# A change to a kernel

A Trainium2 kernel in Tile for eight cores. Each change is traced through the code before it is run; then its result is given, and at the end why.

## The inputs

From the reference program:

~~~python
kernel_name = 'mk_adj_resnorm_d4_adj_r2_861291'
~~~

The reference program's inputs, by name, type and shape, before any split over the cores:

~~~text
x: bfloat16 [8, 1024, 128]
adj: bfloat16 [8, 1024, 1024]
L0_gnn_weight: bfloat16 [256, 128]
L0_gnn_bias: bfloat16 [128]
L1_gnn_w_se: bfloat16 [3, 128]
L1_gnn_b_se: bfloat16 [3]
L1_gnn_conv1_w: bfloat16 [128, 128, 1]
L1_gnn_bn1_g: bfloat16 [128]
L1_gnn_bn1_b: bfloat16 [128]
L1_gnn_bn1_m: bfloat16 [128]
L1_gnn_bn1_v: bfloat16 [128]
L1_gnn_conv2_w: bfloat16 [128, 128, 17]
L1_gnn_bn2_g: bfloat16 [128]
L1_gnn_bn2_b: bfloat16 [128]
L1_gnn_bn2_m: bfloat16 [128]
L1_gnn_bn2_v: bfloat16 [128]
L1_gnn_w_msg: bfloat16 [128, 128]
L1_gnn_b_msg: bfloat16 [128]
L1_gnn_w_ih: bfloat16 [384, 256]
L1_gnn_b_ih: bfloat16 [384]
L1_gnn_w_hh: bfloat16 [384, 128]
L1_gnn_b_hh: bfloat16 [384]
L2_gnn_W_proj: bfloat16 [128, 128]
L2_gnn_a_w: bfloat16 [1, 65]
L2_gnn_bias: bfloat16 [128]
L3_gnn_W: bfloat16 [128, 128]
L3_gnn_conv_w: bfloat16 [4]
L3_gnn_conv_b: bfloat16 [1]
~~~

## The kernel

This version passes the check below.

~~~python
import concourse.tile as tile
from concourse import bass, mybir
from concourse.libnrt import PhysicalAddress, get_dma_mask_from_physical, logical_to_physical_core_id
from concourse.masks import make_identity
F32 = mybir.dt.float32
BF = mybir.dt.bfloat16
ALU = mybir.AluOpType
ACT = mybir.ActivationFunctionType
LN_EPS = 1e-5
T = 8
GUARD = 512
P = 128
N = 1024
def input_shard_spec():
    graph = ("core_a", "core_b", "hbm")
    return {"x": (graph, None, None), "adj": (graph, None, None)}
def kernel(tc: tile.TileContext, ins: dict, outs: list) -> None:
    nc = tc.nc
    with (
        tc.sbuf_pool(name="sb", bufs=1) as sb,
        tc.sbuf_pool(name="wk", bufs=3) as wk,
        tc.sbuf_pool(name="rows", bufs=14) as rows,
        tc.psum_pool(name="pbig", bufs=3) as pbig,
        tc.psum_pool(name="pacc", bufs=2) as pacc,
        nc.allow_non_contiguous_dma(reason="small weight vectors"),
    ):
        build(nc, tc, ins, outs, sb, wk, rows, pbig, pacc)
def build(nc, tc, ins, outs, sb, wk, rows, pbig, pacc):
    ins = {k: v[:] for k, v in ins.items()}
    V, S, G, PE = nc.vector, nc.scalar, nc.gpsimd, nc.tensor
    order = {mybir.EngineType.PE, mybir.EngineType.Activation, mybir.EngineType.DVE, mybir.EngineType.Pool,
             mybir.EngineType.SP}
    mine = sb.tile([P, T, P], BF, name="mine")
    every = sb.tile([P, 8, T, P], BF, name="every")
    outv = outs[0][:].rearrange("r (p t) d -> r p t d", t=T)
    pieces = [(0, 2), (2, 4), (4, 6), (6, 8)]
    with tc.collective(replica_groups=[list(range(8))], shared_outs=[every[:]], sems=len(pieces)) as cc:
        with tc.manual_schedule(engines=order):
            compute(nc, tc, ins, sb, wk, rows, pbig, pacc, mine)
        for arm in tc.SwitchCoreId([mybir.EngineType.Pool, mybir.EngineType.SP], n=128):
            rank = arm.logical % 8
            base = arm.logical - rank
            def phys(r, arm=arm, base=base):
                return logical_to_physical_core_id(base + r, arm.node_id_4, trn_type="TRN2")
            dst = phys(0)
            if rank:
                pa = PhysicalAddress.from_phys(dst, node_id=arm.node_id_4)
                for k, (lo, hi) in enumerate(pieces):
                    cc.remote_dma(every[:, rank, lo:hi, :], mine[:, lo:hi, :], remote_sem=cc.sems[k], pid=pa.pnc,
                                  routing_id=pa.rid,
                                  dma_engine_mask=get_dma_mask_from_physical(phys(rank), dst))
            else:
                cc.wait_entry_barrier(synchronizes=[every[:]])
                for lo in (0, 4):
                    nc.gpsimd.dma_start(out=outv[0, :, lo:lo + 4, :], in_=mine[:, lo:lo + 4, :])
                inc = sum(bin(get_dma_mask_from_physical(phys(r), dst)).count("1") for r in range(1, 8))
                for k, (lo, hi) in enumerate(pieces):
                    cc.wait_inc(cc.sems[k], inc, acquire=[every[:, :, lo:hi, :]])
                    nc.sync.dma_start(out=outv[1:8, :, lo:hi, :].rearrange("r p t d -> p r (t d)"),
                                      in_=every[:, 1:8, lo:hi, :].rearrange("p r t d -> p r (t d)"))
def compute(nc, tc, ins, sb, wk, rows, pbig, pacc, mine):
    V, S, G, PE = nc.vector, nc.scalar, nc.gpsimd, nc.tensor
    def big():
        return pbig.tile([P, 1024], F32, name="big")
    def acc():
        return pacc.tile([P, 512], F32, name="acc")
    def blk(i):
        return slice(i * P, (i + 1) * P)
    def half(k):
        return slice(512 * k, 512 * k + 512)
    def mm(o, l, r, start=True, stop=True):
        PE.matmul(o, l, r, start=start, stop=stop, skip_group_check=not start)
    LNEXP = "natural_log_exp_and_others"
    S.preload_act_table_set(LNEXP)
    ones = sb.tile([P, P], BF, name="ones")
    V.memset(ones[:], 1.0)
    ps = big()
    for k in range(26):
        mm(ps[:, blk(k % 8)], ones[:], ones[:])
    ident = sb.tile([P, P], BF, name="ident")
    make_identity(nc, ident[:])
    xs = sb.tile([P, T, P], BF, name="xs")
    adjA = sb.tile([P, T, N], BF, name="adjA")
    adj = [adjA[:, t, :] for t in range(T)]
    adjv = ins["adj"][0].rearrange("(p t) m -> t p m", t=T)
    w0 = sb.tile([P, 2, P], BF, name="w0")
    nc.scalar.dma_start(out=xs[:], in_=ins["x"][0].rearrange("(p t) d -> p t d", t=T))
    nc.scalar.dma_start(out=w0[:], in_=ins["L0_gnn_weight"].rearrange("(a p) f -> p a f", p=P))
    for t in range(T):
        nc.sync.dma_start(out=adj[t], in_=adjv[t])
    b0 = sb.tile([P, 129], BF, name="b0")
    G.memset(b0[:], 0.0)
    nc.gpsimd.dma_start(out=b0[0:1, 0:P], in_=ins["L0_gnn_bias"].unsqueeze(0))
    mhalf = sb.tile([P, T], F32, name="mhalf")
    G.memset(mhalf[:], -0.5)
    xw = sb.tile([P, T, 129], BF, name="xw")
    G.memset(xw[:, :, 128:129], 1.0)
    awc = sb.tile([P, 3], BF, name="awc")
    aw = ins["L2_gnn_a_w"]
    nc.scalar.dma_start(out=awc[:, 2:3], in_=aw[0:1, 64:65].to_broadcast([P, 1]))
    vrows = sb.tile([8, P], BF, name="vrows")
    for i, nm in enumerate(["bn1_g", "bn2_g", "bn1_v", "bn2_v", "bn1_m", "bn2_m", "bn1_b", "bn2_b"]):
        nc.gpsimd.dma_start(out=vrows[i:i + 1, :], in_=ins["L1_gnn_" + nm].unsqueeze(0))
    h1 = sb.tile([P, N + 16], BF, name="h1")
    G.memset(h1[:, 0:8], 0.0)
    G.memset(h1[:, N + 8:N + 16], 0.0)
    bm = sb.tile([P, P], BF, name="bm")
    bg = sb.tile([P, 512], BF, name="bg")
    BD = sb.tile([P, 8], BF, name="BD")
    for b_ in (bm, bg, BD):
        G.memset(b_[:], 0.0)
    def load(name, shape, src):
        t_ = sb.tile(shape, BF, name=name)
        nc.sync.dma_start(out=t_[:], in_=src)
        return t_
    conv2 = sb.tile([P, P * 17], BF, name="conv2", tag="conv2")
    nc.sync.dma_start(out=conv2[:], in_=ins["L1_gnn_conv2_w"].rearrange("o i k -> o (i k)"))
    conv1 = load("conv1", [P, P], ins["L1_gnn_conv1_w"].rearrange("o i k -> o (i k)"))
    wse = load("wse", [3, P], ins["L1_gnn_w_se"])
    wmsg = load("wmsg", [P, P], ins["L1_gnn_w_msg"])
    wih = load("wih", [P, 3, 256], ins["L1_gnn_w_ih"].rearrange("(a p) k -> p a k", p=P))
    whh = load("whh", [P, 3, P], ins["L1_gnn_w_hh"].rearrange("(a p) k -> p a k", p=P))
    wproj = load("wproj", [P, P], ins["L2_gnn_W_proj"])
    w3 = load("w3", [P, P], ins["L3_gnn_W"])
    nc.sync.dma_start(out=bm[0:1, :], in_=ins["L1_gnn_b_msg"].unsqueeze(0))
    nc.sync.dma_start(out=bg[0:1, 0:384], in_=ins["L1_gnn_b_ih"].unsqueeze(0))
    nc.sync.dma_start(out=bg[1:2, 0:256], in_=ins["L1_gnn_b_hh"][0:256].unsqueeze(0))
    nc.sync.dma_start(out=bg[1:2, 384:512], in_=ins["L1_gnn_b_hh"][256:384].unsqueeze(0))
    for h in range(4):
        nc.sync.dma_start(out=awc[32 * h:32 * h + 32, 0:2], in_=aw[0, 0:64].rearrange("(k d) -> d k", d=32))
    cw = sb.tile([P, 5], BF, name="cw")
    nc.sync.dma_start(out=cw[:, 0:4], in_=ins["L3_gnn_conv_w"].unsqueeze(0).to_broadcast([P, 4]))
    nc.sync.dma_start(out=cw[:, 4:5], in_=ins["L3_gnn_conv_b"].unsqueeze(0).to_broadcast([P, 1]))
    b2 = load("b2", [P, P], ins["L2_gnn_bias"].unsqueeze(0).to_broadcast([P, P]))
    wcol = sb.tile([P, 2], F32, name="wcol")
    E1 = [sb.tile([P, N], BF, name=f"E1_{t}") for t in range(T)]
    E2 = [sb.tile([P, N], BF, name=f"E2_{t}") for t in range(T)]
    epst = sb.tile([P, 1], F32, name="epst")
    G.memset(epst[:], LN_EPS)
    def ln_rstd(y, eps, st, pool=False, late=False, nb=True):
        k = st.shape[1]
        mv = wk.tile([P, k, 2], F32, name=f"mv{k}")
        rs = wk.tile([P, k], F32, name=f"rs{k}")
        for i in range(k):
            V.bn_aggr(out=mv[:, i, :], in_=st[:, i])
        nbs = []
        def root():
            S.activation(out=rs[:], in_=mv[:, :, 1], func=ACT.Ln, bias=epst[:] if isinstance(eps, float) else 0.0)
            S.activation(out=rs[:], in_=rs[:], func=ACT.Exp, scale=-0.5)
        if late and not isinstance(eps, float):
            V.tensor_tensor(out=mv[:, :, 1], in0=mv[:, :, 1], in1=eps, op=ALU.add)
        elif late:
            pass
        elif pool:
            G.tensor_scalar(out=rs[:], in0=mv[:, :, 1], scalar1=1.0, scalar2=eps, op0=ALU.mult, op1=ALU.add)
            G.tensor_tensor(out=rs[:], in0=rs[:], in1=mhalf[:, 0:k], op=ALU.pow)
            if nb:
                nbs.append(wk.tile([P, k], F32, name=f"nb{k}"))
                G.tensor_scalar(out=nbs[0][:], in0=mv[:, :, 0], scalar1=-1.0, scalar2=0.0, op0=ALU.mult, op1=ALU.add)
                G.tensor_tensor(out=nbs[0][:], in0=nbs[0][:], in1=rs[:], op=ALU.mult)
        else:
            assert eps == LN_EPS
            root()
        def row(i):
            return y[i] if isinstance(y, list) else y[:, i, :]
        def apply(i, out, act=False):
            if act:
                if not nbs:
                    nbs.append(wk.tile([P, k], F32, name=f"nb{k}"))
                    V.scalar_tensor_tensor(out=nbs[0][:], in0=mv[:, :, 0], scalar=-1.0, in1=rs[:], op0=ALU.mult,
                                           op1=ALU.mult)
                S.activation(out=out, in_=row(i), func=ACT.Identity, scale=rs[:, i:i + 1],
                             bias=nbs[0][:, i:i + 1])
            else:
                V.tensor_scalar(out=out, in0=row(i), scalar1=mv[:, i, 0:1], scalar2=rs[:, i:i + 1],
                                op0=ALU.subtract, op1=ALU.mult)
        return (root, apply) if late else apply
    def layernorm(y, k, eps, pool=False, late=False):
        st = wk.tile([P, k, 6], F32, name=f"st{k}")
        for i in range(k):
            V.bn_stats(out=st[:, i, :], in_=y[:, i, :])
        return ln_rstd(y, eps, st, pool, late)
    sel = sb.tile([3, P], BF, name="sel")
    G.memset(sel[:], 0.0)
    i3 = ident[0:3, 0:3].unsqueeze(1)
    G.tensor_scalar(out=sel[:, 0:18].rearrange("p (a b) -> p a b", b=3), in0=i3.broadcast_to([3, 6, 3]),
                    scalar1=-2.0, scalar2=1.0, op0=ALU.mult, op1=ALU.mult)
    for c, n in ((32, 6), (64, 3), (105, 3)):
        G.tensor_copy(out=sel[:, c:c + 3 * n].rearrange("p (a b) -> p a b", b=3), in_=i3.broadcast_to([3, n, 3]))
    crow = sb.tile([1, 3, P], BF, name="crow")
    G.memset(crow[:], 0.0)
    for k, c, n in ((0, 6, 6), (0, 15, 3), (0, 35, 3), (0, 41, 6), (0, 67, 6), (0, 108, 6),
                    (1, 15, 3), (1, 44, 3), (1, 70, 3), (1, 111, 3)):
        G.memset(crow[:, k, c:c + n], -1.0)
    G.memset(crow[:, 2, 73:82], 1.0)
    G.memset(crow[:, 2, 96:105], 1.0)
    perm = sb.tile([P, P], BF, name="perm")
    G.memset(perm[:], 0.0)
    G.tensor_copy(out=perm[:, 0:32], in_=ident[:, 32:64])
    G.tensor_copy(out=perm[:, 64:96], in_=ident[:, 96:128])
    identh = sb.tile([P, P], BF, name="identh")
    ident3 = sb.tile([P, P], BF, name="ident3")
    G.tensor_scalar(out=identh[:], in0=ident[:], scalar1=0.5, scalar2=0.0, op0=ALU.mult, op1=ALU.add)
    G.tensor_scalar(out=ident3[:], in0=ident[:], scalar1=3.0, scalar2=0.0, op0=ALU.mult, op1=ALU.add)
    xT = sb.tile([P, N], BF, name="xT")
    ps = big()
    pb = ps[:].bitcast(BF)
    for t in range(T):
        PE.transpose(pb[:, blk(t)], xs[:, t, :], ident[:])
    V.tensor_copy(out=xT[:, half(0)], in_=pb[:, half(0)])
    V.tensor_copy(out=xT[:, half(1)], in_=pb[:, half(1)])
    edge = [(E1, t) for t in range(T)] + [(E2, t) for t in range(T)]
    exd = {}
    VMUL = (11, 13, 15)
    done = {"mask": 0, "exp": 0, "mul": 0}
    def esrc(n):
        dst, t = edge[n]
        return adj[t] if dst is E1 else AT[:, t, :]
    def do_mask(n):
        for _ in range(n):
            k = done["mask"]
            if k == 16:
                return
            done["mask"] += 1
            dst, t = edge[k]
            V.tensor_scalar(out=dst[t][:], in0=esrc(k), scalar1=1e-5, scalar2=None, op0=ALU.is_gt)
    def do_exp(n):
        for _ in range(n):
            k = done["exp"]
            if k == 16:
                return
            done["exp"] += 1
            exd[k] = rows.tile([P, N], BF, name="row")
            dst, t = edge[k]
            col = 0 if dst is E1 else 1
            S.activation(out=exd[k][:], in_=esrc(k), func=ACT.Exp, scale=wcol[:, col:col + 1])
    def do_mul(n):
        for _ in range(n):
            k = done["mul"]
            if k == 16:
                return
            if done["mask"] <= k:
                do_mask(1)
            assert done["exp"] > k
            done["mul"] += 1
            dst, t = edge[k]
            (V if k in VMUL else G).tensor_tensor(out=dst[t][:], in0=dst[t][:], in1=exd[k][:], op=ALU.mult)
    AT = sb.tile([P, T, N], BF, name="AT")
    x1 = sb.tile([P, T, P], BF, name="x1")
    rsum = sb.tile([P, T], F32, name="rsum")
    rinv = sb.tile([P, T], F32, name="rinv")
    def a_trans(t):
        ps = big()
        pb = ps[:, 0:512].bitcast(BF).rearrange("p (m n) -> p m n", m=T)
        src = adj[t].rearrange("p (q m) -> p m q", m=T)
        for m in range(T):
            PE.transpose(pb[:, m, :], src[:, m, :], ident[:])
        (S.copy if t in (3, 5, 7) else V.tensor_copy)(out=AT[:, :, blk(t)], in_=pb)
    l0 = {}
    def l0_mm(t):
        tp, k = divmod(t, 2)
        if k == 0:
            l0[tp] = acc()
        o = l0[tp][:, 129 * k:129 * k + 129]
        mm(o, ones[:], b0[:])
        PE.matmul(o[:, 0:P], xT[:, blk(t)], w0[:, 0, :], start=False, stop=True, skip_group_check=True)
        for m in range(T):
            mm(o, AT[:, m, blk(t)], xw[:, m, :], start=False)
    def l0_ew(tp):
        av = l0[tp][:, 0:258].rearrange("p (k f) -> p k f", k=2)
        y = wk.tile([P, 2, P], F32, name="y")
        V.scalar_tensor_tensor(out=y[:], in0=av[:, :, 0:P], scalar=0.0, in1=xs[:, 2 * tp:2 * tp + 2, :],
                               op0=ALU.max, op1=ALU.add)
        V.tensor_scalar(out=rsum[:, 2 * tp:2 * tp + 2], in0=av[:, :, P], scalar1=1e-9, scalar2=None, op0=ALU.add)
        roots[tp], aps[tp] = layernorm(y, 2, LN_EPS, late=True)
    def x1_out(tp):
        for k in range(2):
            aps[tp](k, x1[:, 2 * tp + k, :])
    roots, aps = {}, {}
    bnc = sb.tile([P, 8], F32, name="bnc")
    bsc = sb.tile([P, 2], F32, name="bsc")
    bsh = sb.tile([P, 2], F32, name="bsh")
    c2s = sb.tile([P, P * 17], BF, name="c2s", tag="c2s")
    c2v = c2s[:].rearrange("o (i k) -> o i k", k=17)
    def bn_cols():
        ps = big()
        pb = ps[:].bitcast(BF)
        PE.transpose(pb[:, 0:8], vrows[:], ident[0:8, 0:8])
        V.tensor_copy(out=bnc[:], in_=pb[:, 0:8])
        G.tensor_scalar(out=bsc[:], in0=bnc[:, 2:4], scalar1=1.0, scalar2=1e-5, op0=ALU.mult, op1=ALU.add)
        G.tensor_tensor(out=bsc[:], in0=bsc[:], in1=mhalf[:, 0:2], op=ALU.pow)
        G.tensor_tensor(out=bsc[:], in0=bsc[:], in1=bnc[:, 0:2], op=ALU.mult)
        G.tensor_tensor(out=bsh[:], in0=bsc[:], in1=bnc[:, 4:6], op=ALU.mult)
        G.tensor_tensor(out=bsh[:], in0=bnc[:, 6:8], in1=bsh[:], op=ALU.subtract)
        G.tensor_scalar(out=c2s[:], in0=conv2[:], scalar1=bsc[:, 1:2], scalar2=1.0, op0=ALU.mult, op1=ALU.mult)
        for h in range(4):
            hs = slice(32 * h, 32 * h + 32)
            G.tensor_copy(out=BD[hs, h:h + 1], in_=awc[hs, 0:1])
            G.tensor_copy(out=BD[hs, 4 + h:5 + h], in_=awc[hs, 1:2])
    a_trans(0)
    ps = big()
    for t in range(T):
        mm(ps[:, blk(t)], xT[:, blk(t)], w0[:, 1, :])
    V.tensor_copy(out=xw[:, 0:4, 0:P], in_=ps[:, half(0)].rearrange("p (t f) -> p t f", f=P))
    S.copy(out=xw[:, 4:8, 0:P], in_=ps[:, half(1)].rearrange("p (t f) -> p t f", f=P))
    a_trans(1)
    a_trans(2)
    V.tensor_copy(out=wcol[:, 0:1], in_=awc[:, 2:3])
    V.tensor_scalar(out=wcol[:, 1:2], in0=awc[:, 2:3], scalar1=0.2, scalar2=None, op0=ALU.mult)
    l0_mm(0)
    do_exp(1)
    a_trans(3)
    do_exp(2)
    l0_mm(1)
    do_mask(2)
    a_trans(4)
    l0_mm(2)
    l0_ew(0)
    a_trans(5)
    roots[0]()
    do_exp(1)
    l0_mm(3)
    bn_cols()
    do_mul(2)
    a_trans(6)
    x1_out(0)
    l0_ew(1)
    l0_mm(4)
    a_trans(7)
    roots[1]()
    l0_mm(5)
    l0_ew(2)
    x1_out(1)
    l0_mm(6)
    l0_mm(7)
    l0_ew(3)
    ps = big()
    pb = ps[:].bitcast(BF)
    srcs = [conv1[:], wmsg[:]] + [wih[:, a, 128 * k:128 * k + 128] for k in range(2) for a in range(3)] + \
        [whh[:, a, :] for a in range(3)] + [wproj[:], w3[:]]
    for i, s_ in enumerate(srcs):
        PE.transpose(pb[:, blk(i)], s_, ident[:])
    wT = sb.tile([P, 13, P], BF, name="wT")
    roots[2]()
    S.copy(out=wT[:, 0:2, :], in_=pb[:, 0:256].rearrange("p (a f) -> p a f", f=P))
    S.copy(out=wT[:, 2:13, :], in_=pb[:, 256:13 * P].rearrange("p (a f) -> p a f", f=P))
    wcv1, wmsT, wi0, wi1, wh, w3T = (wT[:, 0, :], wT[:, 1, :], wT[:, 2:5, :], wT[:, 5:8, :], wT[:, 8:11, :],
                                     wT[:, 12, :])
    x1_out(2)
    roots[3]()
    ps = big()
    for k in range(3):
        mm(ps[:, k:k + 1], crow[:, k, :], ones[0:1, 0:1])
    mm(ps[:, 128:256], wse[:], sel[:])
    lev = sb.tile([P, 3], F32, name="lev")
    wrep = sb.tile([P, P], BF, name="wrep")
    S.copy(out=lev[:], in_=ps[:, 0:3])
    S.copy(out=wrep[:], in_=ps[:, 128:256])
    c2T = sb.tile([P, 17, P], BF, name="c2T")
    def taps(lo, hi, copy):
        ps = big()
        pb = ps[:].bitcast(BF)
        for k in range(lo, hi):
            PE.transpose(pb[:, blk(k - lo)], c2v[:, :, k], ident[:])
        copy(out=c2T[:, lo:hi, :], in_=pb[:, 0:(hi - lo) * P].rearrange("p (a f) -> p a f", f=P))
    x1T = sb.tile([P, N], BF, name="x1T")
    h1v = h1[:, 8:N + 8].rearrange("c (p t) -> c t p", t=T)
    def x1t(k):
        ps = acc()
        pb = ps[:].bitcast(BF)
        for t in range(4):
            PE.transpose(pb[:, blk(t)], x1[:, 4 * k + t, :], ident[:])
        V.tensor_copy(out=x1T[:, half(k)], in_=pb[:, 0:512])
    s32 = sb.tile([P, N], F32, name="s32", tag="f32a")
    def h1_out(lo, hi):
        S.activation(out=h1v[:, :, lo:hi], in_=pc[:].rearrange("c (t p) -> c t p", t=T)[:, :, lo:hi], func=ACT.Relu,
                     bias=bsh[:, 0:1], scale=bsc[:, 0:1])
    def square(k):
        S.activation(out=s32[64:128, half(k)], in_=pd[64:128, half(k)], func=ACT.Square, bias=lev[64:128, 2:3])
    taps(0, 9, S.copy)
    do_exp(1)
    x1_out(3)
    x1t(0)
    x1t(1)
    do_mask(2)
    do_mul(2)
    pc, pd = big(), big()
    for k in range(2):
        mm(pd[:, half(k)], wrep[:], x1T[:, half(k)])
        mm(pc[:, half(k)], wcv1, x1T[:, half(k)])
    taps(9, 17, V.tensor_copy)
    h1_out(0, 66)
    h1_out(66, 128)
    square(0)
    square(1)
    do_exp(1)
    do_mask(2)
    do_mul(1)
    V.tensor_copy(out=s32[0:64, :], in_=pd[0:64, :])
    sH = sb.tile([P, N], BF, name="sH")
    dL = sb.tile([P, N], BF, name="dL")
    dR = sb.tile([P, N], BF, name="dR")
    V.tensor_copy(out=sH[:], in_=s32[:])
    V.scalar_tensor_tensor(out=s32[:], in0=sH[:], scalar=lev[:, 0:1], in1=s32[:], op0=ALU.mult, op1=ALU.add)
    V.tensor_copy(out=sH[:], in_=s32[:])
    V.scalar_tensor_tensor(out=dL[:], in0=sH[:], scalar=lev[:, 1:2], in1=s32[:], op0=ALU.mult, op1=ALU.add)
    V.reciprocal(out=rinv[:], in_=rsum[:])
    msg = sb.tile([P, T, P], BF, name="msg")
    def message(k):
        ps = acc()
        mm(ps[:], ones[:], bm[:].unsqueeze(1).broadcast_to([P, 4, P]))
        for t in range(4):
            mm(ps[:, blk(t)], x1T[:, blk(4 * k + t)], wmsT, start=False)
        S.activation(out=msg[:, 4 * k:4 * k + 4, :], in_=ps[:].rearrange("p (t d) -> p t d", t=4), func=ACT.Relu)
    WV = sb.tile([P, 136], BF, name="WV")
    def proj_weights():
        ps = acc()
        mm(ps[:, 0:8], wproj[:], BD[:])
        G.tensor_copy(out=WV[:, 0:P], in_=wT[:, 11, :])
        V.tensor_copy(out=WV[:, P:136], in_=ps[:, 0:8])
    nmT = sb.tile([P, N], BF, name="nmT")
    ag = []
    kms = {}
    dps = {}
    def dist(m, tile=None):
        ps = dps[m] = tile or big()
        for k in range(2):
            mm(ps[:, half(k)], dL[:, blk(m)], dR[:, half(k)])
        km = rows.tile([P, N], BF, name="row")
        S.activation(out=km[:], in_=ps[:], func=ACT.Exp, scale=-1.0)
        V.tensor_tensor(out=km[:], in0=km[:], in1=AT[:, m, :], op=ALU.mult)
        kms[m] = km
    def nmp(m):
        for k in range(2):
            PE.matmul(ag[k][:], msg[:, m, :], kms[m][:, half(k)], start=(m == 0), stop=(m == T - 1))
    S.preload_act_table_set("exp_and_others")
    xcT = sb.tile([P, N], BF, name="xcT")
    x1q = x1T[:].rearrange("c (t p) -> c p t", t=T)
    do_exp(2)
    for k in range(2):
        o = big()[:, 0:512]
        for j in range(17):
            PE.matmul(o, c2T[:, j, :], h1[:, 512 * k + j:512 * k + j + 512], start=(j == 0), stop=False)
            if k == 0 and j == 8:
                message(0)
            if k == 0 and j == 15:
                message(1)
                do_exp(1)
            if k == 1 and j == 14:
                proj_weights()
            if k == 1 and j == 3:
                ps2 = big()
                for kk in range(2):
                    mm(ps2[:, half(kk)], perm[:], dL[:, half(kk)])
                V.tensor_copy(out=dR[:], in_=ps2[:])
                do_mask(6)
                do_exp(2)
                do_mul(2)
            if k == 1 and j == 10:
                dist(0)
                do_exp(1)
                do_mul(1)
            if k == 1 and j == 15:
                dist(1, ps2)
        PE.matmul(o, ident[:], x1q[:, 64 * k:64 * k + 64, :], start=False, stop=True)
        xo = xcT[:].rearrange("c (t p) -> c p t", t=T)[:, 64 * k:64 * k + 64, :]
        xi = o.rearrange("c (p t) -> c p t", t=T)
        if k == 0:
            V.tensor_scalar(out=xo, in0=xi, scalar1=bsh[:, 1:2], scalar2=0.0, op0=ALU.add, op1=ALU.max)
            do_mask(2)
            do_mul(3)
        else:
            V.tensor_scalar(out=xo, in0=xi, scalar1=bsh[:, 1:2], scalar2=0.0, op0=ALU.add, op1=ALU.max)
    x2 = sb.tile([P, T, P], BF, name="x2")
    x2T = sb.tile([P, N], BF, name="x2T")
    gp, gr, gn = {}, {}, {}
    gcols = {}
    def gate_mm(tp, ks=(0, 1), tile=None):
        if tp not in gp and tp < 3:
            banks = (tile or big())[:].rearrange("p (k f) -> p k f", k=2)
            gp[tp] = [(slice(0, 2), banks)]
            gcols[tp] = [banks[:, k, :] for k in range(2)]
        elif tp not in gp:
            gcols[tp] = [acc()[:] for _ in range(2)]
            gp[tp] = [(slice(k, k + 1), gcols[tp][k].unsqueeze(1)) for k in range(2)]
        for k in ks:
            o = gcols[tp][k]
            t = 2 * tp + k
            mm(o, ones[:], bg[:])
            mm(o[:, 0:256], x1T[:, blk(t)], wh[:, 0:2, :], start=False)
            mm(o[:, 384:512], x1T[:, blk(t)], wh[:, 2, :], start=False)
            mm(o[:, 0:384], xcT[:, blk(t)], wi0, start=False)
    def parts(tp):
        for ks, ap in gp[tp]:
            yield ks, ap, range(ks.start, ks.stop)
    def gate_nm(tp):
        gr[tp] = wk.tile([P, 2, 256], BF, name="rz")
        for ks, ap, kk in parts(tp):
            for k in kk:
                mm(ap[:, k - ks.start, 0:384], nmT[:, blk(2 * tp + k)], wi1, start=False)
        for ks, ap, kk in parts(tp):
            S.activation(out=gr[tp][:, ks, :], in_=ap[:, :, 0:256], func=ACT.Tanh, scale=0.5)
    def gate_n(tp):
        ga = wk.tile([P, 2, P], BF, name="ga")
        gn[tp] = wk.tile([P, 2, P], BF, name="nn")
        for ks, ap, kk in parts(tp):
            V.scalar_tensor_tensor(out=ga[:, ks, :], in0=gr[tp][:, ks, 0:P], scalar=1.0, in1=ap[:, :, 384:512],
                                   op0=ALU.add, op1=ALU.mult)
            for k in kk:
                PE.matmul(ap[:, k - ks.start, 256:384], identh[:], ga[:, k, :], start=False, stop=True,
                          skip_group_check=True)
        for ks, ap, kk in parts(tp):
            S.activation(out=gn[tp][:, ks, :], in_=ap[:, :, 256:384], func=ACT.Tanh)
    gy = {}
    gds = {}
    def gate_d(tp):
        nn = gn[tp]
        xx = x1[:, 2 * tp:2 * tp + 2, :]
        gd = wk.tile([P, 2, P], BF, name="gd")
        V.tensor_tensor(out=gd[:], in0=xx, in1=nn[:], op=ALU.subtract)
        V.tensor_tensor(out=gd[:], in0=gr[tp][:, :, P:256], in1=gd[:], op=ALU.mult)
        gds[tp] = gd
    def gate_y(tp):
        gd, nn, xx = gds[tp], gn[tp], x1[:, 2 * tp:2 * tp + 2, :]
        for ks, ap, kk in parts(tp):
            for k in kk:
                ys = ap[:, k - ks.start, 0:P]
                mm(ys, ident3[:], xx[:, k, :])
                mm(ys, ident[:], nn[:, k, :], start=False)
                mm(ys, ident[:], gd[:, k, :], start=False)
    def gate_st(tp):
        st = wk.tile([P, 2, 6], F32, name="st2")
        ys = []
        for ks, ap, kk in parts(tp):
            for k in kk:
                ys.append(ap[:, k - ks.start, 0:P])
                V.bn_stats(out=st[:, k, :], in_=ys[k])
        gy[tp] = ln_rstd(ys, 4 * LN_EPS, st, pool=True, nb=tp < 1)
    def gate_ln(tp):
        for k in range(2):
            gy[tp](k, x2[:, 2 * tp + k, :], act=tp < 1)
    ur = sb.tile([P, 2, T, 4], F32, name="ur")
    uf, rf = ur[:, 0], ur[:, 1]
    qf = sb.tile([P, T, 4], F32, name="qf")
    hq = sb.tile([P, T, 4, 33], BF, name="hq")
    du = sb.tile([P, T, 4, P], BF, name="du")
    x2b = sb.tile([P, T, P], F32, name="x2b", tag="f32b")
    pt, pvs = {}, {}
    def proj_t(tp):
        ps = pt[tp] = acc() if tp == 3 else big()
        pb = ps[:].bitcast(BF)
        for k in range(2):
            PE.transpose(pb[:, blk(k)], x2[:, 2 * tp + k, :], ident[:])
        S.copy(out=x2T[:, 256 * tp:256 * tp + 256], in_=pb[:, 0:256])
    def proj(tp):
        ts_ = slice(2 * tp, 2 * tp + 2)
        ps = pt[tp]
        for k in range(2):
            mm(ps[:, 128 + 136 * k:264 + 136 * k], x2T[:, blk(2 * tp + k)], WV[:])
        pv = pvs[tp] = ps[:, 128:400].rearrange("p (k f) -> p k f", k=2)
        S.activation(out=uf[:, ts_, :], in_=pv[:, :, 128:132], func=ACT.Exp, scale=0.8)
        S.activation(out=qf[:, ts_, :], in_=pv[:, :, 132:136], func=ACT.Exp, scale=0.2)
        S.activation(out=rf[:, ts_, :], in_=pv[:, :, 132:136], func=ACT.Exp, scale=0.8)
    def proj_u(tp):
        for k in range(2):
            t = 2 * tp + k
            (V if tp == 3 else G).tensor_scalar(out=du[:, t, 0, :], in0=ident[:], scalar1=uf[:, t, 0:1], scalar2=1.0,
                                                op0=ALU.mult, op1=ALU.mult)
    def proj_q(tp):
        ts_ = slice(2 * tp, 2 * tp + 2)
        pv = pvs[tp]
        V.tensor_tensor(out=hq[:, ts_, :, 0:32], in0=pv[:, :, 0:128].rearrange("p k (h d) -> p k h d", h=4),
                        in1=qf[:, ts_, :].unsqueeze(3).broadcast_to([P, 2, 4, 32]), op=ALU.mult)
    chk = sb.tile([P, 4], BF, name="chk")
    cnt = sb.tile([1, 1], mybir.dt.int32, name="cnt")
    def guard_check(k, src, op, lim):
        junk = wk.tile([P, 64], BF, name="junk")
        V.tensor_scalar(out=junk[:, 0:src.shape[1]], in0=src, scalar1=lim, scalar2=1.0, op0=op, op1=ALU.min,
                        accum_out=chk[:, k:k + 1])
    gs_ps = []
    def guard_sums(lo, hi):
        if lo == 0:
            gs_ps.append(acc())
        for j in range(lo, hi):
            for i in range(T):
                PE.matmul(gs_ps[0][:, i:i + 1], E2[j][:, blk(i)], ones[:, 0:1], start=(j == 0 and i == 0),
                          stop=(j == T - 1), skip_group_check=True)
    def guard_edges():
        guard_check(2, gs_ps[0][:, 0:T], ALU.is_ge, 1e-4)
        guard_check(3, gs_ps[0][:, 0:T], ALU.is_le, 1e4)
    cwf = sb.tile([P, 5], F32, name="cwf")
    G.tensor_copy(out=cwf[:], in_=cw[:])
    wr = sb.tile([P, 4, T], F32, name="wr")
    for k in range(3):
        G.tensor_scalar(out=wr[:, k, :], in0=rsum[:], scalar1=cwf[:, k:k + 1], scalar2=0.0, op0=ALU.mult, op1=ALU.add)
    G.tensor_scalar(out=wr[:, 3, :], in0=rsum[:], scalar1=cwf[:, 4:5], scalar2=0.0, op0=ALU.mult, op1=ALU.add)
    rsum5 = sb.tile([P, T], F32, name="rsum5")
    G.tensor_scalar(out=rsum5[:], in0=rsum[:], scalar1=5.0, scalar2=0.0, op0=ALU.mult, op1=ALU.add)
    eps5 = sb.tile([P, T], F32, name="eps5")
    G.tensor_tensor(out=eps5[:], in0=rsum5[:], in1=rsum5[:], op=ALU.mult)
    G.tensor_scalar(out=eps5[:], in0=eps5[:], scalar1=LN_EPS, scalar2=0.0, op0=ALU.mult, op1=ALU.add)
    ag += [acc(), acc()]
    for m in range(2, T):
        dist(m)
        nmp(m - 2)
        if m == 3:
            do_exp(1)
            do_mul(1)
        if m == 5:
            gtile = big()
    gate_mm(0, [0], gtile)
    nmp(T - 2)
    gate_mm(0, [1])
    nmp(T - 1)
    do_exp(1)
    do_mul(1)
    gate_mm(1, [0], dps[6])
    for tp in range(4):
        qs = slice(256 * tp, 256 * tp + 256)
        (V.tensor_copy if tp % 2 else S.copy)(out=nmT[:, qs], in_=ag[tp // 2][:, 256 * (tp % 2):256 * (tp % 2) + 256])
    gate_nm(0)
    gate_mm(1, [1])
    gate_nm(1)
    do_exp(1)
    do_mul(1)
    gate_mm(2, tile=dps[7])
    gate_n(0)
    gate_nm(2)
    gate_d(0)
    gate_mm(3)
    gate_nm(3)
    gate_n(1)
    gate_y(0)
    gate_n(2)
    gate_d(1)
    gate_y(1)
    gate_n(3)
    do_exp(2)
    do_mul(1)
    gate_st(0)
    gate_d(2)
    gate_y(2)
    gate_d(3)
    gate_y(3)
    gate_st(1)
    gate_ln(0)
    do_mask(1)
    gate_st(2)
    proj_t(0)
    gate_st(3)
    proj(0)
    gate_ln(1)
    proj_t(1)
    proj_u(0)
    gate_ln(2)
    proj(1)
    proj_t(2)
    gate_ln(3)
    proj_u(1)
    proj(2)
    proj_t(3)
    do_mul(1)
    proj_q(0)
    proj_u(2)
    proj(3)
    proj_u(3)
    proj_q(1)
    proj_q(2)
    proj_q(3)
    for tp in range(4):
        G.tensor_copy(out=hq[:, 2 * tp:2 * tp + 2, :, 32], in_=qf[:, 2 * tp:2 * tp + 2, :])
    guard_sums(0, 8)
    guard_edges()
    for h in range(1, 4):
        for t in range(T):
            G.tensor_scalar(out=du[:, t, h, :], in0=ident[:], scalar1=uf[:, t, h:h + 1], scalar2=1.0, op0=ALU.mult,
                            op1=ALU.mult)
    y3 = sb.tile([P, T, P], F32, name="y3", tag="f32a")
    st3 = sb.tile([P, T, 2, 6], F32, name="st3")
    aggs, Rs = {}, {}
    units = [(h, j) for h in range(4) for j in range(T)]
    kinds = "AADADPADAPADPADAPPDADPADPADPADPA"
    order = (
        "t0 t1 c0 t2 c1 m0 t3 d2 t4 c3 g0 d4 t5 t6 c5 m1 g2 t7 m3 c6 t8 d7 g1 g3 c8 t9 m6 g4 c9 t10 m8 m5 "
        "t11 c10 t12 d11 g6 m9 g7 c12 t13 m10 t14 c13 t15 m12 d14 g5 c15 g8 t16 A0 t17 c16 m13 Z0 t18 m15 g9 "
        "c17 m16 t19 d18 g10 c19 g11 t20 B0 m17 t21 d20 t22 c21 g12 g13 m19 Y0 t23 c22 m21 t24 d23 g14 c24 "
        "t25 m22 g15 t26 c25 m24 A1 t27 d26 g16 c27 t28 Z1 g17 m25 g18 c28 t29 m27 B1 t30 d29 t31 c30 Y1 g19 "
        "m28 g20 g21 c31 m30 g22 N0 N1 g23 N2 g24 N3 N4 g25 A2 g26 g27 m31 g28 Z2 g29 N5 g30 N6 N7 g31 B2 A3 "
        "Y2 "
    )
    def att_t(u):
        h, j = units[u]
        ps = pss[u] = big()
        for i in range(T):
            mm(ps[:, blk(i)], E1[i][:].rearrange("p (q m) -> p m q", m=T)[:, j, :], du[:, i, h, :])
    def att_c(u):
        h, j = units[u]
        Rs[u] = rows.tile([P, N], BF, name="row")
        S.activation(out=Rs[u][:], in_=pss[u][:], func=ACT.Copy, scale=rf[:, j, h:h + 1])
    def att_d(u):
        h, j = units[u]
        Rs[u] = rows.tile([P, N], BF, name="row")
        V.scalar_tensor_tensor(out=Rs[u][:], in0=pss[u][:], scalar=rf[:, j, h:h + 1], in1=E2[j][:], op0=ALU.mult,
                               op1=ALU.max)
    def att_max(u):
        j = units[u][1]
        R = Rs[u]
        if kinds[u] == "P":
            i16 = mybir.dt.int16
            G.tensor_tensor(out=R[:].bitcast(i16), in0=R[:].bitcast(i16), in1=E2[j][:].bitcast(i16), op=ALU.max)
        else:
            V.tensor_tensor(out=R[:], in0=R[:], in1=E2[j][:], op=ALU.max)
    nagg = [0] * 4
    def att_agg(u):
        h, j = units[u]
        n = nagg[h]
        nagg[h] += 1
        if n == 0:
            aggs[h] = acc()
        av = aggs[h][:, 0:264].rearrange("p (t d) -> p t d", t=T)
        for i in range(T):
            PE.matmul(av[:, i, :], Rs[u][:, blk(i)], hq[:, j, h, :], start=(n == 0 and i == 0), stop=(n == T - 1),
                      skip_group_check=True)
    zs = {}
    def head_A(h):
        av = aggs[h][:, 0:264].rearrange("p (t d) -> p t d", t=T)
        den = wk.tile([P, T], F32, name="den")
        z = zs[h] = wk.tile([P, T, 32], F32, name="z")
        V.reciprocal(out=den[:], in_=av[:, :, 32])
        V.tensor_tensor(out=z[:], in0=av[:, :, 0:32], in1=den[:].unsqueeze(2).broadcast_to([P, T, 32]), op=ALU.mult)
    def head_Z(h):
        G.tensor_tensor(out=zs[h][:], in0=zs[h][:], in1=x2b[:, :, 32 * h:32 * h + 32], op=ALU.add)
    def head_B(h):
        V.scalar_tensor_tensor(out=zs[h][:], in0=zs[h][:], scalar=0.5, in1=zs[h][:], op0=ALU.mult, op1=ALU.max)
    def head_Y(h):
        G.tensor_tensor(out=y3[:, :, 32 * h:32 * h + 32], in0=zs[h][:], in1=x2[:, :, 32 * h:32 * h + 32], op=ALU.add)
    def stats_N(t):
        V.bn_stats(out=st3[:, t, 0, :], in_=y3[:, t, 0:64])
    def guard_flag():
        ps = acc()
        mm(ps[0:1, 0:4], ones[:, 0:1], chk[:])
        cntf = sb.tile([1, 1], F32, name="cntf")
        V.tensor_reduce(out=cntf[:], in_=ps[0:1, 0:4], axis=mybir.AxisListType.X, op=ALU.add)
        V.tensor_copy(out=cnt[:], in_=cntf[:])
    def exact_attention():
        with tc.For_i(0, T, 1) as t:
            ps = acc()
            mm(ps[:, 0:P], x2T[:, bass.ds(t * P, P)], WV[:, 0:P])
            V.tensor_copy(out=hq[:, bass.ds(t, 1), :, 0:32], in_=ps[:, 0:P].rearrange("p (o h d) -> p o h d", h=4, o=1))
        V.memset(hq[:, :, :, 32], 1.0)
        with tc.For_i(0, T, 1) as t:
            av = adjA[:, bass.ds(t, 1), :].rearrange("p o (q m) -> p (o m) q", m=T)
            pa = acc()
            mm(pa[:, 0:4], x2T[:, bass.ds(t * P, P)], WV[:, P:P + 4])
            slf = wk.tile([P, 4], F32, name="slf")
            V.tensor_copy(out=slf[:], in_=pa[:, 0:4])
            mkv = mk[:].rearrange("p (m q) -> p m q", m=T)
            scv = sc[:].rearrange("p (m q) -> p m q", m=T)
            V.tensor_scalar(out=mkv, in0=av, scalar1=1e-5, scalar2=-9e15, op0=ALU.is_le, op1=ALU.mult)
            with tc.For_i(0, 4, 1) as h:
                ps = big()
                for k in range(2):
                    mm(ps[:, half(k)], WV[:, bass.ds(h + (P + 4), 1)].broadcast_to([P, P]), x2T[:, half(k)])
                V.scalar_tensor_tensor(out=scv, in0=av, scalar=wcol[:, 0:1],
                                       in1=ps[:].rearrange("p (m q) -> p m q", m=T), op0=ALU.mult, op1=ALU.add)
                V.tensor_scalar(out=sc[:], in0=sc[:], scalar1=slf[:, bass.ds(h, 1)], scalar2=None, op0=ALU.add)
                V.scalar_tensor_tensor(out=sc[:], in0=sc[:], scalar=0.2, in1=sc[:], op0=ALU.mult, op1=ALU.max)
                V.tensor_tensor(out=sc[:], in0=sc[:], in1=mk[:], op=ALU.add)
                mx = wk.tile([P, 1], F32, name="mx")
                V.tensor_reduce(out=mx[:], in_=sc[:], axis=mybir.AxisListType.X, op=ALU.max, negate=True)
                pr = rows.tile([P, N], BF, name="row")
                S.activation(out=pr[:], in_=sc[:], func=ACT.Exp, bias=mx[:])
                ps = big()
                pb = ps[:].bitcast(BF)
                for j in range(T):
                    PE.transpose(pb[:, blk(j)], pr[:, blk(j)], ident[:])
                pt = rows.tile([P, N], BF, name="row")
                V.tensor_copy(out=pt[:], in_=pb[:, 0:N])
                a = acc()
                for j in range(T):
                    PE.matmul(a[:, 0:33], pt[:, blk(j)], hq[:, j, bass.ds(h, 1), :], start=(j == 0), stop=(j == T - 1))
                dn = wk.tile([P, 1], F32, name="dn")
                zz = wk.tile([P, 32], F32, name="zz")
                hs = bass.ds(h * 32, 32)
                V.reciprocal(out=dn[:], in_=a[:, 32:33])
                V.scalar_tensor_tensor(out=zz[:], in0=a[:, 0:32], scalar=dn[:], in1=x2b[:, bass.ds(t, 1), hs],
                                       op0=ALU.mult, op1=ALU.add)
                V.scalar_tensor_tensor(out=zz[:], in0=zz[:], scalar=0.5, in1=zz[:], op0=ALU.mult, op1=ALU.max)
                V.tensor_tensor(out=y3[:, bass.ds(t, 1), hs], in0=zz[:], in1=x2[:, bass.ds(t, 1), hs], op=ALU.add)
            layernorm(y3[:, bass.ds(t, 1), :], 1, LN_EPS)(0, x3[:, bass.ds(t, 1), :])
    sc = sb.tile([P, P * 17], BF, name="sc", tag="conv2")[:, 0:2 * N].bitcast(F32)
    mk = sb.tile([P, P * 17], BF, name="mk", tag="c2s")[:, 0:2 * N].bitcast(F32)
    x3 = sb.tile([P, T, P], BF, name="x3")
    flat = ur[:].rearrange("p a t h -> p (a t h)")
    guard_check(0, flat, ALU.is_ge, 1.2e-7)
    guard_check(1, flat, ALU.is_le, 8.8e6)
    V.tensor_tensor(out=x2b[:], in0=x2[:], in1=b2[:].unsqueeze(1).broadcast_to([P, T, P]), op=ALU.add)
    pss = {}
    calls = dict(t=att_t, c=att_c, d=att_d, m=att_max, g=att_agg, A=head_A, Z=head_Z, B=head_B, Y=head_Y, N=stats_N)
    for op in order.split():
        if op == "g4":
            guard_flag()
        if op == "N0":
            S.preload_act_table_set(LNEXP)
        if op == "t24":
            holds = nc.values_load(cnt[0:1, 0:1], min_val=0, max_val=4 * P)
        if op != "A3":
            calls[op[0]](int(op[1:]))
    def row3():
        return rows.tile([P, N], BF, name="row")[:].rearrange("p (t f) -> p t f", t=T)
    h3 = sb.tile([P, T, P], F32, name="h3", tag="f32b")
    head_A(3)
    z = zs[3]
    g0, g1 = slice(0, 4), slice(4, 8)
    G.tensor_tensor(out=z[:, g1, :], in0=z[:, g1, :], in1=x2b[:, g1, 96:128], op=ALU.add)
    V.tensor_tensor(out=z[:, g0, :], in0=z[:, g0, :], in1=x2b[:, g0, 96:128], op=ALU.add)
    for gs in (g0, g1):
        V.scalar_tensor_tensor(out=z[:, gs, :], in0=z[:, gs, :], scalar=0.5, in1=z[:, gs, :], op0=ALU.mult, op1=ALU.max)
    G.tensor_tensor(out=y3[:, g1, 96:128], in0=z[:, g1, :], in1=x2[:, g1, 96:128], op=ALU.add)
    V.tensor_tensor(out=y3[:, g0, 96:128], in0=z[:, g0, :], in1=x2[:, g0, 96:128], op=ALU.add)
    mv3 = wk.tile([P, T, 2], F32, name="mv3")
    rs3 = wk.tile([P, T], F32, name="rs3")
    nb3 = wk.tile([P, T], F32, name="nb3")
    def x3_stats(gs):
        for t in range(gs.start, gs.stop):
            V.bn_stats(out=st3[:, t, 1, :], in_=y3[:, t, 64:128])
    def x3_aggr(gs):
        for t in range(gs.start, gs.stop):
            V.bn_aggr(out=mv3[:, t, :], in_=st3[:, t])
    def x3_root(gs):
        S.activation(out=rs3[:, gs], in_=mv3[:, gs, 1], func=ACT.Ln, bias=epst[:])
        S.activation(out=rs3[:, gs], in_=rs3[:, gs], func=ACT.Exp, scale=-0.5)
    def x3_nb(gs):
        V.scalar_tensor_tensor(out=nb3[:, gs], in0=mv3[:, gs, 0], scalar=-1.0, in1=rs3[:, gs], op0=ALU.mult,
                               op1=ALU.mult)
    def x3_act(t):
        S.activation(out=x3[:, t, :], in_=y3[:, t, :], func=ACT.Identity, scale=rs3[:, t:t + 1], bias=nb3[:, t:t + 1])
    def x3_dve(t):
        V.tensor_scalar(out=x3[:, t, :], in0=y3[:, t, :], scalar1=mv3[:, t, 0:1], scalar2=rs3[:, t:t + 1],
                        op0=ALU.subtract, op1=ALU.mult)
    x3_stats(g0)
    x3_aggr(g0)
    x3_root(g0)
    x3_stats(g1)
    x3_nb(g0)
    x3_act(0)
    x3_aggr(g1)
    x3_root(g1)
    x3_dve(1)
    x3_dve(2)
    x3_dve(3)
    x3_nb(g1)
    x3_act(4)
    x3_dve(5)
    x3_act(6)
    x3_dve(7)
    with tc.If(holds < GUARD):
        exact_attention()
    x3T, c, x5 = rows.tile([P, N], BF, name="row"), row3(), row3()
    hk, cs = {}, {3: c}
    for step in (2, 1, 0):
        hk[step] = row3()
        if step:
            cs[step] = row3()
    def hk_make(step):
        for t in range(T):
            G.tensor_scalar(out=hk[step][:, t, :], in0=h3[:, t, :], scalar1=wr[:, step, t:t + 1],
                            scalar2=0.0 if step else wr[:, 3, t:t + 1], op0=ALU.mult, op1=ALU.add)
    def step_mm(a, g, m, step):
        for k in range(4):
            PE.matmul(a[:, blk(k)], AT[:, m, blk(4 * g + k)], cs[step + 1][:, m, :], start=(m == 0 and k == 0),
                      stop=False, skip_group_check=True)
    def step_end(a, g, step):
        PE.matmul(a[:, 0:512], ident[:], hk[step][:, 4 * g:4 * g + 4, :], start=False, stop=True,
                  skip_group_check=True)
        for k in range(4):
            t = 4 * g + k
            if k % 2:
                S.activation(out=cs[step][:, t, :], in_=a[:, blk(k)], func=ACT.Copy, scale=rinv[:, t:t + 1])
            else:
                V.tensor_scalar(out=cs[step][:, t, :], in0=a[:, blk(k)], scalar1=rinv[:, t:t + 1], scalar2=None,
                                op0=ALU.mult)
    def h_t(tp):
        ps = big()
        pb = ps[:].bitcast(BF)
        for k in range(2):
            PE.transpose(pb[:, blk(k)], x3[:, 2 * tp + k, :], ident[:])
        V.tensor_copy(out=x3T[:, 256 * tp:256 * tp + 256], in_=pb[:, 0:256])
    def h_mm(tp):
        ts_ = slice(2 * tp, 2 * tp + 2)
        ps = big()
        for k in range(2):
            mm(ps[:, blk(k)], x3T[:, blk(2 * tp + k)], w3T)
        pv = ps[:, 0:256].rearrange("p (t f) -> p t f", t=2)
        S.activation(out=c[:, ts_, :], in_=pv, func=ACT.Copy, scale=cwf[:, 3:4])
        V.tensor_copy(out=h3[:, ts_, :], in_=pv)
    a2 = [acc(), acc()]
    h_t(0)
    h_t(1)
    h_mm(0)
    h_t(2)
    h_mm(1)
    h_t(3)
    for g in range(2):
        for m in range(2):
            step_mm(a2[g], g, m, 2)
    h_mm(2)
    for g in range(2):
        for m in range(2, 4):
            step_mm(a2[g], g, m, 2)
    h_mm(3)
    for step in (2, 1, 0):
        hk_make(step)
    for t in range(T):
        V.tensor_scalar(out=x5[:, t, :], in0=x3[:, t, :], scalar1=rsum5[:, t:t + 1], scalar2=None, op0=ALU.mult)
    for g in range(2):
        for m in range(4, T):
            step_mm(a2[g], g, m, 2)
        step_end(a2[g], g, 2)
    for g in range(2):
        a = big()
        for m in range(T):
            step_mm(a, g, m, 1)
        step_end(a, g, 1)
    fin = {}
    def last_mm(tp, ms):
        if ms[0] == 0:
            fin[tp] = acc() if tp % 2 else big()
            mm(fin[tp][:, 0:256], ident[:], hk[0][:, 2 * tp:2 * tp + 2, :])
        for m in ms:
            for k in range(2):
                mm(fin[tp][:, blk(k)], AT[:, m, blk(2 * tp + k)], cs[1][:, m, :], start=False)
    relus = {}
    def last_relu(tp):
        z = relus[tp] = wk.tile([P, 256], BF, name="z2")
        S.activation(out=z[:], in_=fin[tp][:, 0:256], func=ACT.Relu, scale=4.0)
    def last_add(tp):
        for src in (x5[:, 2 * tp:2 * tp + 2, :], relus[tp][:]):
            PE.matmul(fin[tp][:, 0:256], ident[:], src, start=False, stop=True, skip_group_check=True)
    def last_st(tp):
        fin[tp] = layernorm(fin[tp][:, 0:256].rearrange("p (k f) -> p k f", k=2), 2, eps5[:, 2 * tp:2 * tp + 2],
                            late=True)
    def last_out(tp):
        for k in range(2):
            fin[tp][1](k, mine[:, 2 * tp + k, :], act=(k == 1))
    ma, mb = range(4), range(4, T)
    last_mm(0, ma)
    last_mm(1, ma)
    last_mm(0, mb)
    for tp in range(4):
        last_relu(tp)
        if tp >= 1:
            fin[tp - 1][0]()
            last_out(tp - 1)
        if tp < 3:
            last_mm(tp + 1, mb if tp == 0 else ma)
        last_add(tp)
        if 0 < tp < 3:
            last_mm(tp + 1, mb)
        last_st(tp)
    fin[3][0]()
    last_out(3)
~~~

## The check

Each version is built for the chip and then run in the instruction-level simulator with its race detector on. The run must end, and the outputs must be finite and agree with the reference within bounds. A version can fail by a data race, a semaphore race, a deadlock, NaN or inf, wrong values, a read of memory that it has not written, or a refusal by the build. The simulator fills memory that was never written with NaN and refuses most reads of bytes that still belong to an earlier tile. Tile gives a tile its slot at its first write; tiles of one tag take their slots in the order in which the code first writes them, while other ready work may be reordered; a deadlock over slots is found when the kernel is built.

## Change 1, to the kernel above

~~~diff
--- before.py
+++ after.py
@@ -152,8 +152,7 @@
         elif late:
             pass
         elif pool:
-            G.tensor_scalar(out=rs[:], in0=mv[:, :, 1], scalar1=1.0, scalar2=eps, op0=ALU.mult, op1=ALU.add)
-            G.tensor_tensor(out=rs[:], in0=rs[:], in1=mhalf[:, 0:k], op=ALU.pow)
+            G.tensor_scalar(out=rs[:], in0=mv[:, :, 1], scalar1=eps, scalar2=-0.5, op0=ALU.add, op1=ALU.pow)
             if nb:
                 nbs.append(wk.tile([P, k], F32, name=f"nb{k}"))
                 G.tensor_scalar(out=nbs[0][:], in0=mv[:, :, 0], scalar1=-1.0, scalar2=0.0, op0=ALU.mult, op1=ALU.add)
@@ -211,7 +210,7 @@
     V.tensor_copy(out=xT[:, half(1)], in_=pb[:, half(1)])
     edge = [(E1, t) for t in range(T)] + [(E2, t) for t in range(T)]
     exd = {}
-    VMUL = (11, 13, 15)
+    VMUL = (11, 13, 14, 15)
     done = {"mask": 0, "exp": 0, "mul": 0}
     def esrc(n):
         dst, t = edge[n]
@@ -636,7 +635,6 @@
     gate_y(1)
     gate_n(3)
     do_exp(2)
-    do_mul(1)
     gate_st(0)
     gate_d(2)
     gate_y(2)
@@ -644,23 +642,23 @@
     gate_y(3)
     gate_st(1)
     gate_ln(0)
-    do_mask(1)
     gate_st(2)
     proj_t(0)
     gate_st(3)
+    do_mask(2)
     proj(0)
     gate_ln(1)
     proj_t(1)
     proj_u(0)
     gate_ln(2)
+    proj_t(2)
     proj(1)
-    proj_t(2)
     gate_ln(3)
     proj_u(1)
+    proj_t(3)
     proj(2)
-    proj_t(3)
+    proj_q(0)
     do_mul(1)
-    proj_q(0)
     proj_u(2)
     proj(3)
     proj_u(3)
@@ -669,8 +667,6 @@
     proj_q(3)
     for tp in range(4):
         G.tensor_copy(out=hq[:, 2 * tp:2 * tp + 2, :, 32], in_=qf[:, 2 * tp:2 * tp + 2, :])
-    guard_sums(0, 8)
-    guard_edges()
     for h in range(1, 4):
         for t in range(T):
             G.tensor_scalar(out=du[:, t, h, :], in0=ident[:], scalar1=uf[:, t, h:h + 1], scalar2=1.0, op0=ALU.mult,
@@ -800,6 +796,12 @@
     for op in order.split():
         if op == "g4":
             guard_flag()
+        if op == "c0":
+            do_mul(1)
+        if op in ("t3", "t4"):
+            guard_sums(4 * (op == "t4"), 4 + 4 * (op == "t4"))
+        if op == "g0":
+            guard_edges()
         if op == "N0":
             S.preload_act_table_set(LNEXP)
         if op == "t24":
~~~

### Trace

1. The hunks, in order.
- `ln_rstd`, branch `pool`: two GpSimd instructions become one `G.tensor_scalar` with `op0=ALU.add, op1=ALU.pow`. It touches `rs2`, `mv2` and, no longer, `mhalf`.
- `VMUL` gains 14: the multiply of `E2[6]` moves from G to V.
- After `gate_n(3)`, `do_mul(1)` goes.
- `do_mask(1)` after `gate_ln(0)` becomes `do_mask(2)` after `gate_st(3)`.
- `proj_t(2)` and `proj_t(3)` move up one place (tags `big`, `acc`); `proj_q(0)` moves ahead of `do_mul(1)`.
- `guard_sums(0, 8)` and `guard_edges()` leave their place before the `du` loop.
- The unit loop gains `do_mul(1)` at `c0`, `guard_sums` at `t3` and `t4`, and `guard_edges` at `g0`.

2. Does the fused root give the same number? Old: `mv*1.0 + eps`, then power `mhalf`, which `G.memset(mhalf[:], -0.5)` fills. New: `(mv + eps) ^ -0.5`. The only caller with `pool=True` is `gate_st`, with `eps` equal to `4 * LN_EPS`, a float, so both scalars are immediates. The input `mv[:, :, 1]` is [P, 2] in SBUF and `rs` is [P, 2] in SBUF. GpSimd touches no PSUM here, which the Trainium skill's page on PSUM forbids it. The argument is variance plus 4e-5, so it is positive. The power operation already runs on this engine through `tensor_tensor`; whether the two-scalar form accepts it as `op1` is something the Trainium skill does not say. The shapes and memories are legal, and a small doubt stays.

3. Does dropping the intermediate write of `rs` leave a reader without data? The next reader for tp 0 is `G.tensor_tensor(out=nbs[0][:], in0=nbs[0][:], in1=rs[:], ...)`, and for tp 1 to 3 it is V's `apply`. Both follow the single write of `rs`. `mhalf` still serves `bn_cols`.

4. Do the edge counters still reach 16? Multiplies: 2 after `bn_cols`, 4 after `x1t(1)`, 5 after `square(1)`, 8 at the end of k=0, 10 at j=3, 11 at j=10, 12 at m=3, 13 after `nmp(T - 1)`, 14 after `gate_nm(1)`. The next is now the call after `proj_q(0)` (edge 14), then `c0` (edge 15). Total 16.
Masks: 2, 4, 6, 8, then `do_mask(6)` gives 14, and the moved `do_mask(2)` gives 16 before either remaining multiply.
Exponentials: 1, 3, 4, 5, 6, 8, 9, 11, 12, 13, 14, 15, and `do_exp(2)` after `gate_n(3)` makes the 16th and returns at `if k == 16`. So `assert done["exp"] > k` holds for 14 and 15.

5. Do the longer-lived `exd[14]` and `exd[15]` starve the tag `row` (14 slots)? In write order, `exd` 0–10 are rows 0–10, `km0` 11, `exd11` 12, `km1` to `km3` 13–15, `exd12` 16, `km4` to `km7` 17–20, and `exd13` to `exd15` 21–23. `exd15` needs row 9 free, and edge 9 was multiplied at j=3. `Rs[0]` is row 24 and needs row 10, whose edge was multiplied at j=10. Row 22, `exd14`, is wanted only by the thirteenth `Rs`, and row 23 by the fourteenth. Both multiplies are written before `c0` makes the first `Rs`. No slot waits on a later instruction.

6. Is any `E2` tile read before its multiply? Edge 14 writes `E2[6]`; edge 15 writes `E2[7]`. Before `c0` come only `t0` and `t1`, which read `E1`. `m0` reads `E2[0]` and `d2` reads `E2[2]`. `guard_sums(0, 4)` reads 0–3 and `guard_sums(4, 8)` at `t4` reads 4–7, after the `do_mul(1)` at `c0`. The V multiply and its PE or G readers touch the same tile, so Tile's tracking orders them.

7. Does `proj_t(2)` one place earlier find a `big` slot? The three `big` tiles held ahead of `proj_t(0)` are the gate tiles 0, 1 and 2 (`gtile`, `dps[6]`, `dps[7]`). `proj_t(0)` follows `gate_ln(0)`, `proj_t(1)` follows `gate_ln(1)`, and `proj_t(2)` still follows `gate_ln(2)`, the last reader of gate tile 2. Its input `x2[:, 4:6]` is written by that same `gate_ln(2)`. `t0` wants the slot of `pt[0]`, last read by `proj_q(0)`; `t1` and `t2` follow `proj_q(1)` and `proj_q(2)`. `t3` wants the slot of `pss[0]`, last read by `c0`, and `t4` that of `pss[1]`, read by `c1`; both come earlier in `order`.

8. The tag `acc` has two slots. Gate 3 holds both; call them a and b. `proj_t(3)` still comes after `gate_ln(3)`, which reads both for the last time, so `pt[3]` takes a. The sums tile, created at `t3`, takes b. `g0` first runs `guard_edges()`, the last reader of b, and then `aggs[0]` takes a, free since `proj_q(3)`. `guard_flag` at `g4` takes b. `aggs[1]` at `g8` takes b after `guard_flag`'s `V.tensor_reduce`. There is no third simultaneous holder.

9. Can the split accumulation lose its partial sums? `start=(j == 0 and i == 0)` sets the first flag once. The page on PSUM states that this clears the whole 2 KiB bank's bits, so columns 1–7 at j=0 overwrite and j≥1 adds. Between the halves PE runs `att_t(3)`, whose `start=True` matmuls go to a `big` tile, in other banks. `gs_ps[0]` keeps its bank, since its last readers are in `guard_edges`. The second call has `lo` 4, so no new tile is made, and `stop=(j == T - 1)` falls in it. The sums are complete.

10. Is there an ordering cycle between queues in program order? PE at `t4` waits for V's edge-15 multiply. V ahead of it holds `proj_q`, the `x2b` add and checks 0 and 1, all dependent on PE work before `t0`. V at `g0` waits for PE's `guard_sums(4, 8)`, which needs nothing later from V. Of PE's operations in the unit loop, `d2` needs only `t2`. The dependences run forward only.

11. `guard_edges` now follows checks 0 and 1. The four checks write different columns of `chk`, and `guard_flag` at `g4` reads all four after `g0`. `junk` has three slots and its fourth allocation needs the first check finished, which is earlier on V. `src.shape[1]` is 8 for the sums, inside 64. `holds` is loaded at `t24`, after `cnt`.

12. The moved `do_mask(2)` writes fresh `E2[6]` and `E2[7]` from `AT`, complete long before. The `wk` tags `mv2`, `rs2` and `st2` keep their order: the fourth, in `gate_st(3)`, follows `gate_ln(0)`. Moving edge 14 to V adds a `tensor_tensor` with two full-partition inputs, both starting at partition 0, so the Trainium skill's rule on Vector inputs in different quadrants does not apply.

13. Weighing: no slot, flag or producer is out of place. The riskiest new access is PE's `guard_sums(4, 8)` reading `E2[7]` at `t4`; it is closed by `if op == "c0": do_mul(1)`, which is written earlier. What remains is whether the builder takes `pow` as second operation of the GpSimd two-scalar form; nothing printed speaks against it. The forecast is a pass.

Verdict before the run: it passes the check (chance of passing: 82 in 100).

### Result

The version was refused by the build.

~~~text
AssertionError: tensor_scalar on nc.gpsimd: op0=add and op1=pow must each be one of bypass, add, subtract, mult, max, min, is_equal, is_gt, is_ge, is_le, is_lt, the Pool engine's TENSOR_SCALAR op set (neuron-cc: NCC_IXCG966 "Instruction engine check failed (Pool)"; a bit-vector op pair is a Vector-engine-only form there, NCC_IBIR766). not_equal and the bit-vector ops run on nc.vector.tensor_scalar; divide, pow, mod and abs_max on neither engine's tensor_scalar
~~~

## Trying a fix

Steps 2 and 13 of the trace left open whether the two-scalar GpSimd form takes a power as its second operation. The message settles that: on nc.gpsimd, op0=add is in the listed set and op1=pow is not, and pow runs on neither engine's tensor_scalar. The root needs the tensor_tensor power with mhalf back.

~~~diff
--- before.py
+++ after.py
@@ -153,5 +153,6 @@
             pass
         elif pool:
-            G.tensor_scalar(out=rs[:], in0=mv[:, :, 1], scalar1=eps, scalar2=-0.5, op0=ALU.add, op1=ALU.pow)
+            G.tensor_scalar(out=rs[:], in0=mv[:, :, 1], scalar1=1.0, scalar2=eps, op0=ALU.mult, op1=ALU.add)
+            G.tensor_tensor(out=rs[:], in0=rs[:], in1=mhalf[:, 0:k], op=ALU.pow)
             if nb:
                 nbs.append(wk.tile([P, k], F32, name=f"nb{k}"))
~~~

The pair mult, add lies in the printed set, and the tensor_tensor power is the form that the passing kernel used here and that bn_cols still uses. No other tensor_scalar names pow. What the refusal may have hidden is the reordering: slots of big, acc and row, and the split guard sums. Steps 4, 5, 6, 8 and 9 hold on a recount, so a pass is likely. Chance of passing: 88 in 100.

The patched version was refused by the build.

~~~text
(TensorTensor: I-1325)Source Kernel "test_kernel:timed_kernel"File "kernel.py",line 707 [ERROR] [NCC_EBIR039] Integer operation max with dtype int16 not supported on Pool engine - This operation/dtype combination is not supported on Pool engine. Bitwise ops (and, or, xor, not) are only supported on DVE for 32-bit integers. abs_value_int is a unary op and not valid for TensorTensor.
~~~

### A second try, on top of the first

The first fault is gone: the build no longer names op1=pow, and another refusal that it hid now shows. Counted from the hunk header that puts proj_q(3) at 667, plus the restored line, line 707 is the G.tensor_tensor in att_max. It views R and E2[j] as int16 and takes ALU.max, which the message calls unsupported on the Pool engine. No line of the change touches it; the kernel above, said to pass, holds the same call, and the printed text does not explain why it was taken there. The int16 view serves only to compare bit patterns: both operands are non-negative bf16, so a bf16 maximum gives the same values. A repair needs that maximum in a form the build takes. The other branch has it, on V, with the same operands; a float maximum on G has no printed precedent here. No other integer view goes to G.

~~~diff
--- before.py
+++ after.py
@@ -703,9 +703,5 @@
         j = units[u][1]
         R = Rs[u]
-        if kinds[u] == "P":
-            i16 = mybir.dt.int16
-            G.tensor_tensor(out=R[:].bitcast(i16), in0=R[:].bitcast(i16), in1=E2[j][:].bitcast(i16), op=ALU.max)
-        else:
-            V.tensor_tensor(out=R[:], in0=R[:], in1=E2[j][:], op=ALU.max)
+        V.tensor_tensor(out=R[:], in0=R[:], in1=E2[j][:], op=ALU.max)
     nagg = [0] * 4
     def att_agg(u):
~~~

Every maximum in `att_max` now takes the V form that the units of kind A already use, so the refused instruction is gone. Each waits only for its earlier att_c and the earlier multiply of E2[j], so no queue cycle arises and the row tiles keep their order. V carries more work, which affects no value. The remaining risk is a further refusal behind this one, or a fault in the split guard sums. Chance of passing: 85 in 100.

The patched version passed the check.

The run confirms that both refusals are gone and that the outputs agree with the reference within bounds, with the moved multiplies, masks and split guard sums in place. It does not show by itself that the guard sums are right: where they make `holds` fall below `GUARD`, `exact_attention()` computes the result instead. The version was not run on a chip. The first patch cures the change's fault and gives up its single-instruction root. The second cures a refusal at a line that the change left alone and gives up Pool's share of the maxima. Whether that line had to move is not proven, since the kernel above passed with it.

## Why change 1 failed

The rule comes from the first message: in a `tensor_scalar` the engine has to allow both operations. Before the change the first of the two instructions held only a multiply and an add, and the power stood in the two-tensor form, with its exponent read from a filled tile.

The second message gives another rule, about operation and dtype together in a two-tensor instruction on Pool. The change does not touch the call in `att_max` that met it. The runs leave open why the same call was taken in the kernel above.

On a chip. The build refuses this version, so no program exists and nothing reaches a chip.

The trace in hindsight. Step 2 went wrong. It named the open question, whether the two-scalar form accepts the power as `op1`, and then let "a small doubt stays" weigh little. Step 13 came back to exactly this doubt and dismissed it with "nothing printed speaks against it", which closes a question on the absence of a rule. "The power operation already runs on this engine through `tensor_tensor`" speaks for another instruction only.

The printed code gave a hint. Both Pool powers, in `ln_rstd` and in `bn_cols`, are `G.tensor_tensor` against `mhalf`, a tile filled with -0.5 for that purpose alone. In the kernel before the change every `G.tensor_scalar` uses only `mult` and `add` (some `mult` twice), often with an idle constant 1.0 or 0.0. The hint falls short of proof; the list itself is in the message.

The remaining steps on slots, flags and edge order do not bear on the first refusal, and the patched version passed with that order in place. The second refusal could not be foreseen from the change: its hunks do not touch `att_max`, and the kernel that holds the same lines is stated to pass.

To carry over. When a change fuses operations into a `tensor_scalar`, check each of `op0` and `op1` against what that instruction allows on that engine: by this message `pow` is refused in `tensor_scalar` on both GpSimd and Vector, although GpSimd's `tensor_tensor` with `pow` builds here.
